# A change to a kernel

A Trainium2 kernel in raw Bass. Each change is traced through the code before it is run; then its result is given, and at the end why.

## The inputs

From the reference program:

~~~python
kernel_name = 'mk_hybrid_d1_jaxref_r4_de6e15'
~~~

The reference program's inputs, by name, type and shape:

~~~text
L0_attn_a_x: float32 [8, 512, 256]
L0_attn_a_ln1_g: float32 [256]
L0_attn_a_ln1_b: float32 [256]
L0_attn_a_ln2_g: float32 [256]
L0_attn_a_ln2_b: float32 [256]
L0_attn_a_rms_w: float32 [256]
L0_attn_a_in_proj_w: float32 [256, 512]
L0_attn_a_conv_w: float32 [256, 4]
L0_attn_a_conv_b: float32 [256]
L0_attn_a_x_proj_w: float32 [256, 96]
L0_attn_a_dt_proj_w: float32 [64, 256]
L0_attn_a_dt_proj_b: float32 [256]
L0_attn_a_A_log: float32 [256, 16]
L0_attn_a_D_param: float32 [256]
L0_attn_a_out_proj_w: float32 [256, 256]
L0_attn_a_ffn_w1: float32 [256, 1024]
L0_attn_a_ffn_b1: float32 [1024]
L0_attn_a_ffn_w2: float32 [1024, 256]
L0_attn_a_ffn_b2: float32 [256]
L0_attn_b_w_att_val: float32 [16, 16, 16]
L0_attn_b_wv_w: float32 [256, 256]
L0_attn_b_wv_b: float32 [256]
L0_attn_b_out_w: float32 [256, 256]
L0_attn_b_out_b: float32 [256]
L0_ffn_wf: float32 [256, 256]
L0_ffn_uf: float32 [256, 256]
L0_ffn_bf: float32 [256]
L0_ffn_wi: float32 [256, 256]
L0_ffn_ui: float32 [256, 256]
L0_ffn_bi: float32 [256]
L0_ffn_wc: float32 [256, 256]
L0_ffn_uc: float32 [256, 256]
L0_ffn_bc: float32 [256]
L0_ffn_wo: float32 [256, 256]
L0_ffn_uo: float32 [256, 256]
L0_ffn_bo: float32 [256]
L0_ffn_in_c: float32 [256]
~~~

## The kernel

This version passes the check below. Parts that the changes do not touch are left out, as marked.

~~~python
import numpy as np
import concourse.bass as bass
from concourse import mybir
from contextlib import ExitStack
F32 = mybir.dt.float32
BF16 = mybir.dt.bfloat16
ALU = mybir.AluOpType
ACT = mybir.ActivationFunctionType
AXIS = mybir.AxisListType
P = 128
D = 256
NB, L = 8, 512
NT = L // P
NF = D // P
NS = 16
SG = 4
# ... lines 17 to 22 left out
NH, HD = 16, 16
HU = NH // 2
# ... lines 25 to 38 left out
NU = 2 * NB
NSC = HU * NT
# ... lines 41 to 43 left out
    def up(self, ins, by=1):
        ins.then_inc(self.sem, by)
        self.n += by
def first_uses():
    place, who = {}, []
    def use(engine, name, b, count):
        for k in range(count):
            place[name, b, k] = len(who)
            who.append(engine)
    for i in range(-2, NB + 2):
        mid, front, back, gate = (0 <= i + d < NB for d in (1, 2, -1, -2))
# ... lines 55 to 74 left out
        if gate:
            use("dve", "gc", i - 2, 2)
        if back:
            use("dve", "ffn_out", i - 1, 2)
        if gate:
            use("dve", "gf", i - 2, 2)
        if front:
            use("act", "fturn", i + 2, 2)
    return place, who
def second_uses():
    place, who = {}, []
    def use(name, engine):
        place[name] = len(who)
# ... lines 88 to 122 stand in the diff
    use(("on", u), "act")
    use(("o", last, 0), "dve")
    use(("o", last, 1), "dve")
    use(("gturn", last, 0), "act")
    use(("gturn", last, 1), "act")
    use(("gf", last, 1), "act")
    use(("xwo", last, 0), "dve")
    use(("xwo", last, 1), "dve")
    return place, who
def build(nc, t_in, out):
    ctx = ExitStack()
    with ctx:
        sem = lambda name: ctx.enter_context(nc.semaphore(name))
        psum = ctx.enter_context(nc.psum_tensor("psum", [P, 8, L], F32))
        bank = lambda i: psum[:, i, :]
        halves = lambda v: v.rearrange("p (u d) -> p u d", u=2)
        kn = lambda ap: ap.rearrange("(k p) n -> p k n", p=P)
        rows_of = lambda ap: ap.rearrange("t p d -> p t d")
        dram = lambda name, shape, dt: nc.dram_tensor(name, shape, dt, kind="Internal").ap()
# ... lines 142 to 146 left out
        x1_dram, x3_dram = (dram(f"x_after_{n}", (NB, NT, P, D), F32) for n in ("mamba", "attention"))
        xwo1_dram, xwo2_dram = (dram(f"xwo_{n}", (NB, NT, P, D), F32) for n in ("first", "second"))
# ... lines 149 to 157 left out
        tok = lambda v: v.rearrange("p (t d) -> p t d", t=NT)
        feat = lambda v: v.rearrange("p (f t) -> p f t", f=NF)
# ... lines 160 to 175 left out
        over_tiles = lambda r: r.unsqueeze(1).to_broadcast([P, NT, D])
# ... lines 177 to 188 left out
        x_front, xi_pad = sb1("x_front", NT, D), sb1("xi_pad", NF, TAPS - 1 + L)
        sz = [sb1(f"sz{i}", NF, L) for i in range(2)]
        dbc, dd_out = sb1("dbc", L), sb1("dd_out", NF, 2, L)
        NSLOT = 6
        ddb = [sb1(f"ddb{i}", 2, L) for i in range(NSLOT)]
        bcb = [sb1(f"bcb{i}", 2, 2, L) for i in range(2)]
        dA = [psum[:, 2 * i:2 * i + 2, :] for i in range(2)]
        NHB = 8
        hb = [sb1(f"hb{i}", 2, L) for i in range(NHB)]
        T0, T1 = (sb1(f"front{i}", NT * D) for i in range(2))
        mid0, mid1 = (sb1(f"middle{i}", NT * D) for i in range(2))
# ... lines 200 to 206 stand in the diff
        mx = [sb2(f"mx{i}", NSC) for i in range(2)]
        nm, nm_parts = sb2("nm", P), sb2("nm_parts", 3, P, dt=BF16)
        rden = sb2("rden", NT, HU)
# ... lines 210 to 220 stand in the diff
        att = ExitStack()
        sb3 = lambda name, *shape, dt=F32: place(att, name, *shape, dt=dt)
        qp = [sb3(f"qp{i}", HU, L, dt=BF16) for i in range(3)]
        kp = [sb3(f"kp{i}", HU, L, dt=BF16) for i in range(3)]
        parts = [sb3(f"parts_sb{i}", 3, NF, L, dt=BF16) for i in range(2)]
        v_sb = [sb3(f"v_sb{i}", NT, NH, VW) for i in range(2)]
        att.close()
        out_x = [place(third, f"out_x{i}", NT, D) for i in range(NB - 1)]
        out_xwo = [place(third, f"out_xwo{i}", NT, D) for i in range(NB - 1)]
# ... lines 230 to 249 left out
        c2_init, x2_in, xwo_in = sem("c2_init"), [sem(f"x2_in{i}") for i in range(2)], [sem(f"xwo_in{i}") for i in range(2)]
        xc2_ok, th2_ok, x2_ok, a_var, a_rstd, xa_ok, x2b_ok = (sem(n) for n in ("xc2_ok", "th2_ok", "x2_ok", "a_var", "a_rstd", "xa_ok", "x2b_ok"))
        m2_pe, m2_act, m2_dve, cast_ok, sub_ok, v_ok = (sem(n) for n in ("m2_pe", "m2_act", "m2_dve", "cast_ok", "sub_ok", "v_ok"))
# ... lines 253 to 256 left out
        g_var, g_rstd, xr2_ok, p2_ok, c2_new = (sem(n) for n in ("g_var", "g_rstd", "xr2_ok", "p2_ok", "c2_new"))
        x3_sent, xwo2_sent = [sem(f"x3_sent{i}") for i in range(2)], [sem(f"xwo2_sent{i}") for i in range(2)]
# ... lines 259 to 284 left out
        def sp_first(e):
# ... lines 286 to 302 left out
            def bc_load(b, q):
# ... lines 304 to 306 left out
                src = bc_dram[b % 2].rearrange("(c s q g) t -> s q c (g t)", c=2, s=SG, q=2)
                for c in range(2):
                    e.dma_start(bcb[q][:, c].rearrange("p g t -> p (g t)"),
                                src[:, q, c].unsqueeze(0).to_broadcast([EB, SG, 2 * L])).then_inc(bc_in[q], 16)
            def dd_load(b, j):
# ... lines 312 to 318 left out
                e.dma_start(ddb[n % NSLOT], dd_dram[b % 2][j * EB:(j + 1) * EB].unsqueeze(1)
                            .to_broadcast([EB, SG, 2, L])).then_inc(dd_in[n % NSLOT], 16)
            for i in range(-2, NB + 2):
                s, mid, front, back, gate = (0 <= i + d < NB for d in (0, 1, 2, -1, -2))
# ... lines 323 to 333 left out
                if gate:
                    ring_out(e, "xwo", i - 2, 1)
                    e.dma_start(rows_of(xwo1_dram[i - 2]), tok(G2)).then_inc(xwo1_sent[(i - 2) % 2], 16)
# ... lines 337 to 346 left out
                if s:
# ... lines 348 to 351 left out
                    e.dma_start(xh_back, rows_of(xh_dram[i % 4])).then_inc(xh_back_in, 16)
# ... lines 353 to 367 left out
                if front:
# ... lines 369 to 372 left out
                    e.dma_start(rows_of(xh_dram[b % 4]), x_front).then_inc(xh_sent[b % 4], 16)
# ... lines 374 to 378 left out
                if back:
                    ring_out(e, "ffn_out", i - 1, 1)
                    e.dma_start(rows_of(x1_dram[i - 1]), x_back).then_inc(x1_sent[(i - 1) % 2], 16)
        def dve_first(e, own):
# ... lines 383 to 405 left out
            def first_front():
# ... lines 407 to 409 left out
                e.tensor_tensor(tok(T0), tok(T0), over_tiles(row("ln1_b")), ALU.add).then_inc(h_ok, 1)
                e.wait_ge(h_ok, 1)
                e.wait_ge(xn_ok, 1)
                e.tensor_tensor(x_front, x_front, tok(T0), ALU.add).then_inc(xh_ok, 1)
            def norm_moments(src, which, var):
                moments(src, bg_stats[which], bg_mv[which]).then_inc(var, 1)
# ... lines 416 to 462 left out
                own.up(e.scalar_tensor_tensor(bank(4), x, col("D", f), bank(4), ALU.mult, ALU.add))
# ... lines 464 to 466 left out
            def back_sum(b):
                e.wait_ge(xh_back_in, 16 * (b + 1))
                for u in range(2):
                    tiles = slice(2 * u, 2 * u + 2)
                    ring_done(e, "out", b, u)
                    e.tensor_tensor(xh_back[:, tiles, :], halves(ring("out", b, u)), xh_back[:, tiles, :], ALU.add).then_inc(r_dve, 1)
# ... lines 473 to 477 left out
            def back_new(b):
                e.wait_ge(xs_ok, b + 1)
                for u in range(2):
                    tiles = slice(2 * u, 2 * u + 2)
                    ring_done(e, "ffn_out", b, u)
                    e.tensor_tensor(x_back[:, tiles, :], halves(ring("ffn_out", b, u)), x_back[:, tiles, :], ALU.add).then_inc(r_dve, 1)
# ... lines 484 to 487 left out
            def gate_in(b):
                ring_out(e, "gi", b, 1)
                for f in range(NF):
                    e.wait_ge(gth_ok, 4 * b + f + 1)
                    e.scalar_tensor_tensor(feat(X1)[:, f, :], feat(X1)[:, f, :], 1.0, ring("gc", b, f), ALU.add, ALU.mult).then_inc(r_dve, 1)
            def gate_state(b):
# ... lines 494 to 498 left out
                for f in range(NF):
                    e.wait_ge(gth_ok, 4 * b + 3 + f)
                    e.scalar_tensor_tensor(c_state[:, f, :], ring("gf", b, f), 1.0, c_state[:, f, :], ALU.add, ALU.mult).then_inc(r_dve, 1)
# ... lines 502 to 506 left out
            for i in range(-1, NB + 2):
                s, mid, front, back, gate = (0 <= i + d < NB for d in (0, 1, 2, -1, -2))
# ... lines 509 to 539 left out
        def act_first(e, own):
# ... lines 541 to 624 left out
            def apply(src, dst, which, done):
                for t in range(NT):
                    ins = e.activation(dst[:, t, :], src[:, t, :], ACT.Identity, scale=bg_rs[which][:, t:t + 1], bias=bg_nb[which][:, t:t + 1])
                ins.then_inc(done, 1)
# ... lines 629 to 647 left out
            def gate_turned(b):
                for f in range(NF):
                    ring_done(e, "gturn", b, f)
                    e.activation(feat(X0)[:, f, :], ring("gturn", b, f), ACT.Copy).then_inc(r_act, 1)
            def gate_xwo(b):
                for u in range(2):
                    ring_done(e, "xwo", b, u)
                    e.activation(tok(G2)[:, 2 * u:2 * u + 2, :], halves(ring("xwo", b, u)), ACT.Copy).then_inc(r_act, 1)
            def gate_i(b):
                for f in range(NF):
                    ring_done(e, "gi", b, f)
                    e.activation(feat(X1)[:, f, :], ring("gi", b, f), ACT.Tanh, bias=half_bias[:, 2 + f:3 + f], scale=0.5).then_inc(r_act, 1)
            def gate_c(b):
                for f in range(NF):
                    ring_done(e, "gc", b, f)
                    e.activation(ring("gc", b, f), ring("gc", b, f), ACT.Tanh, bias=col("bc", f), scale=1.0).then_inc(gth_ok, 1)
            def gate_f(b):
                for f in range(NF):
                    ring_done(e, "gf", b, f)
                    e.activation(ring("gf", b, f), ring("gf", b, f), ACT.Tanh, bias=half_bias[:, f:f + 1], scale=0.5).then_inc(gth_ok, 1)
            for i in range(-2, NB + 2):
                s, mid, front, back, gate = (0 <= i + d < NB for d in (0, 1, 2, -1, -2))
# ... lines 670 to 728 left out
        def pool_first(e, own):
# ... lines 730 to 760 left out
            def front_scale(b):
# ... lines 762 to 764 left out
                e.tensor_tensor(tok(T0), tok(T0), over_tiles(row("ln1_b")), ALU.add).then_inc(h_ok, 1)
            def front_sum(b):
                e.wait_ge(h_ok, b + 1)
                e.wait_ge(xn_ok, b + 1)
                e.tensor_tensor(x_front, x_front, tok(T0), ALU.add).then_inc(xh_ok, 1)
# ... lines 770 to 796 left out
            for i in range(-2, NB + 2):
                s, mid, front, back, gate = (0 <= i + d < NB for d in (0, 1, 2, -1, -2))
# ... lines 799 to 830 left out
        def pe_first(e):
            e.wait_ge(w_small, 64)
            def turn(src, f, to):
# ... lines 834 to 844 left out
            def turned(name, b, src):
                for f in range(NF):
                    ring_free(e, name, b, f)
                    turn(tok(src), f, ring(name, b, f)).then_inc(r_pe, 1)
            def front(b):
# ... lines 850 to 902 left out
            def gate_turn(b):
                e.wait_ge(xr_ok, b + 1)
                turned("gturn", b, G0)
            def gate_xwo(b):
                if b == 0:
                    e.wait_ge(w_gate, 64)
                ring_out(e, "gturn", b, 1)
                for u in range(2):
                    ring_free(e, "xwo", b, u)
                    token_product(ring("xwo", b, u), u, feat(X0), wo).then_inc(r_pe, 1)
# ... lines 913 to 965 left out
        PLACE, WHO = second_uses()
        LAST_BANKS = (0, 1, 5, 6, 7)
        misc = lambda name: bank(2 + PLACE[name] % 3)
        def misc_done(e, name):
            e.wait_ge(m2_pe, PLACE[name] + 1)
        def misc_out(e, name):
            k = PLACE[name]
            if WHO[k] == "act":
                e.wait_ge(m2_act, WHO[:k + 1].count("act"))
            else:
                e.wait_ge(m2_dve, WHO[:k + 1].count("dve"))
# ... lines 977 to 983 left out
        def scores_at(p, s):
            u, n = (p + 1, 16 + s) if s < 16 else (p + 2, s - 16)
            return (u, n) if 0 <= u < NU else None
        def sp_second(e):
            e.wait_ge(yT_ok, 2 * NB)
            e.wait_ge(xh_sent[(NB - 1) % 4], 16 * ((NB - 1) // 4 + 1))
            e.dma_start(w_v, kn(t_in["w_v"])).then_inc(w_att, 16)
            e.dma_start(att_rows, t_in["att_rows"].partition_broadcast(P)).then_inc(w_att, 16)
            e.dma_start(w_o, kn(t_in["w_o"])).then_inc(w_att, 16)
            e.dma_start(w_q, t_in["w_q"].rearrange("p (f m) -> p f m", f=NF)).then_inc(w_att, 16)
            def x_load(b):
# ... lines 995 to 1002 stand in the diff
                i = b % 2
                if b >= 2:
                    for u in (2 * b - 4, 2 * b - 3):
# ... lines 1006 to 1015 left out
            def fetch(u):
                b, f, s = u // 2, u % 2, u % 3
                if u >= 3:
                    e.wait_ge(st_pe, NSC * (u - 2))
                for n, name, dst in ((1, "k", kp[s]), (0, "q", qp[s])):
                    e.wait_ge(part_sent[2 * n + b % 2], 96 * (b // 2 + 1))
                    r = 0
                    for cs in QK_ROWS[name]:
                        block = slice(r, r + len(cs) * HD)
# ... lines 1025 to 1030 stand in the diff
                b, odd = p // 2, p % 2
                if 0 <= p + 2 < NU:
                    fetch(p + 2)
                if odd and b + 2 < NB:
                    if b + 3 < NB and b + 3 >= 2:
# ... lines 1036 to 1044 stand in the diff
                    if u >= 2:
                        e.wait_ge(nm_in[(u - 2) % 3], 16 * ((u - 2) // 3 + 1))
                    e.dma_start(max_dram[u % 2].rearrange("c r t -> r c t"), nm_parts[0:NSC]).then_inc(nm_sent, 16)
                    e.wait_ge(nm_sent, 16 * (u + 1))
                    if u >= 3:
                        e.wait_ge(st_pe, NSC * (u - 2))
                    e.dma_start(qp[u % 3][NROW:NROW + 3, :, :],
                                max_dram[u % 2].rearrange("c (h r) t -> c h (r t)", h=HU)).then_inc(nm_in[u % 3], 16)
# ... lines 1053 to 1061 stand in the diff
                e.wait_ge(x3_sent[b % 2], 16 * (b // 2 + 1))
                e.dma_start(out_x[b], rows_of(x3_dram[b])).then_inc(out_in[b], 16)
                e.wait_ge(xwo2_sent[b % 2], 16 * (b // 2 + 1))
# ... lines 1065 to 1071 stand in the diff
        def dve_second(e, own):
            e.wait_ge(yT_ok, 2 * NB)
            e.wait_ge(w_att, 64)
            for u in range(2):
                e.wait_ge(cuo_pe, u + 1)
                e.tensor_tensor(cuo[:, 2 * u:2 * u + 2, :], halves(bank(5 + u)), att_rows[:, 2, :].unsqueeze(1).to_broadcast([P, 2, D]),
# ... lines 1078 to 1081 left out
            def spread(src, which, half):
                for t in (2 * half, 2 * half + 1):
                    ins = e.bn_stats(stats[which][:, t, :], src[:, t, :])
                own.up(ins)
            def spread_end(which, var):
                e.wait_ge(own.sem, own.n)
                for t in range(NT):
                    ins = e.bn_aggr(mv[which][:, t, :], stats[which][:, t, :])
                own.up(ins)
                e.wait_ge(own.sem, own.n)
                e.tensor_scalar(rstd[which].unsqueeze(2), mv[which][:, :, 1:2], EPS, None, ALU.add).then_inc(var, 1)
            def apply(src, dst, which, half):
                for t in (2 * half, 2 * half + 1):
                    ins = e.tensor_scalar(dst[:, t, :], src[:, t, :], mv[which][:, t, 0:1], rstd[which][:, t:t + 1],
                                          ALU.subtract, ALU.mult)
                return ins
# ... lines 1098 to 1125 left out
            def divide(u, k):
                misc_done(e, ("ends", u, k))
                p5 = misc(("ends", u, k)).rearrange("p (t h e) -> p t h e", t=2, e=VW)
                own.up(e.reciprocal(rden[:, 2 * k:2 * k + 2, :].unsqueeze(3), p5[:, :, :, HD:HD + 1]))
                e.wait_ge(own.sem, own.n)
                if u > 0:
                    misc_done(e, ("on", u - 1))
                for t in (2 * k, 2 * k + 1):
                    ins = e.tensor_tensor(on[:, t, :].rearrange("p (h e) -> p h e", e=HD), p5[:, t % 2, :, 0:HD],
                                          rden[:, t, :].unsqueeze(2).to_broadcast([P, HU, HD]), ALU.mult)
                ins.then_inc(m2_dve, 1)
            def x3_add(b, k):
                if k == 0:
# ... lines 1139 to 1161 stand in the diff
                    e.wait_ge(sub_ok, 2)
                    e.tensor_tensor(feat(H0), feat(A2), parts[0][:, 0, :, :], ALU.subtract).then_inc(sub_ok, 1)
                else:
                    e.wait_ge(cast_ok, 4)
# ... lines 1166 to 1177 stand in the diff
                    e.wait_ge(sub_ok, 1 if n else 3)
                elif n == 1:
                    src = feat(A1)
                    misc_out(e, ("turn", 0, 1))
                else:
                    src = feat(A2)
                    misc_out(e, ("q", 0, 1))
                e.tensor_copy(parts[n][:, c, :, :], src).then_inc(cast_ok, 1)
            def v_add(b, t):
                if b == 0 and t == 0:
                    e.wait_ge(set_v, 4)
                    e.wait_ge(w_att, 64)
                if b >= 2 and t == 0:
                    e.wait_ge(pv_pe, 8 * (2 * b - 2))
                misc_done(e, ("v", b, t // 2))
                ps = halves(misc(("v", b, t // 2)))
                ins = e.tensor_tensor(v_sb[b % 2][:, t, :, 0:HD], ps[:, t % 2, :].rearrange("p (h e) -> p h e", e=HD),
                                      att_rows[:, 0, :].rearrange("p (h e) -> p h e", e=HD), ALU.add)
                if t % 2 == 1:
                    ins.then_inc(m2_dve, 1)
            def gate_p(b, f):
                misc_out(e, ("gi", b, f))
                misc_out(e, ("gc", b, f))
                e.scalar_tensor_tensor(feat(H0)[:, f, :], feat(H0)[:, f, :], 1.0, feat(H3)[:, f, :], ALU.add, ALU.mult).then_inc(p2_ok, 1)
# ... lines 1202 to 1208 left out
            def gate_state(b, f):
# ... lines 1210 to 1212 left out
                e.scalar_tensor_tensor(c_state[:, f, :], feat(H3)[:, f, :], 0.5, feat(H0)[:, f, :], ALU.mult, ALU.add).then_inc(c2_new, 1)
            for p in range(-4, NU):
                b, odd = p // 2, p % 2
                end, front, gate, out_, val = 0 <= p - 1 < NU, b + 2 < NB, 0 <= b - 1 < NB, 0 <= b - 1 < NB, 0 <= b + 1 < NB
                for s in range(NSC):
                    if scores_at(p, s):
                        top(p, s)
                    if s in (0, 1) and odd and front:
                        front_apply(b + 2, s)
                    if s == 0 and not odd and 0 <= b - 2 < NB:
                        gate_keep(b - 2, 1)
                    if s in (1, 2) and not odd and 0 <= b - 2 < NB:
# ... lines 1225 to 1260 stand in the diff
                if p == -3:
                    first_cast(1, 0)
                    first_cast(1, 1)
                    first_cast(0, 0)
# ... lines 1265 to 1267 left out
            last = NB - 1
            gate_keep(last - 1, 1)
            gate_state(last - 1, 0)
            values_out(NU - 1, 1)
            gate_state(last - 1, 1)
# ... lines 1273 to 1280 left out
            for f in range(NF):
                e.wait_ge(last_act, 3 + f)
                e.scalar_tensor_tensor(feat(H0)[:, f, :], feat(H0)[:, f, :], 1.0, feat(H3)[:, f, :], ALU.add, ALU.mult).then_inc(p2_ok, 1)
# ... lines 1284 to 1294 left out
            def out_sum(b):
                if b == 0:
                    e.wait_ge(cuo_ok, 4)
                if b < last:
                    e.wait_ge(out_in[b], 32)
                    e.tensor_tensor(out_xwo[b], out_xwo[b], cuo, ALU.add).then_inc(out_dve, 1)
                else:
                    e.wait_ge(xwo2_sent[(b - 1) % 2], 16 * ((b - 1) // 2 + 1))
                    for k in range(2):
                        misc_done(e, ("xwo", b, k))
                        tiles = slice(2 * k, 2 * k + 2)
                        ins = e.tensor_tensor(tok(H2)[:, tiles, :], halves(misc(("xwo", b, k))), cuo[:, tiles, :], ALU.add)
# ... lines 1307 to 1313 stand in the diff
            for b in range(NB):
                if b + 2 < NB:
                    out_sum(b + 2)
                out_add(b)
        def act_second(e, own):
# ... lines 1319 to 1322 left out
            def weigh(p, s):
                n = NSC * p + s
                e.wait_ge(st_pe, n + 1)
                if n >= NPW:
                    e.wait_ge(pv_pe, (n - NPW) // 4 + 1)
                e.activation(pw[n % NPW], bank(5 + n % 2), ACT.Exp, scale=HD ** -0.5).then_inc(exp_ok, 1)
            def front_tanh(b):
                e.wait_ge(xc2_ok, b + 1)
                e.activation(xw[b % 2], xw[b % 2], ACT.Tanh).then_inc(th2_ok, 1)
            def front_turned(b, f):
# ... lines 1333 to 1336 left out
                e.activation(feat(A1)[:, f, :], misc(("turn", b, f)), ACT.Copy).then_inc(m2_act, 1)
            def front_q(b, f):
# ... lines 1339 to 1341 left out
                e.activation(feat(A2)[:, f, :], misc(("q", b, f)), ACT.Copy).then_inc(m2_act, 1)
            def cast(b, n, c, f):
                if c == 0:
                    src = feat(A1 if n else A2)
                    misc_out(e, ("turn" if n else "q", b, f))
                else:
                    src = feat(A0)
# ... lines 1349 to 1355 left out
            def on_out(u):
# ... lines 1357 to 1359 left out
                e.activation(oT[:, u % 2, :], misc(("on", u)), ACT.Copy).then_inc(m2_act, 1)
            def gate_turned(b, f):
                misc_done(e, ("gturn", b, f))
                e.activation(feat(H1)[:, f, :], misc(("gturn", b, f)), ACT.Copy).then_inc(m2_act, 1)
            def gate_xwo(b, k):
                if b > 0:
                    e.wait_ge(xwo2_sent[(b - 1) % 2], 16 * ((b - 1) // 2 + 1))
                misc_done(e, ("xwo", b, k))
                e.activation(tok(H2)[:, 2 * k:2 * k + 2, :], halves(misc(("xwo", b, k))), ACT.Copy).then_inc(m2_act, 1)
            def gate_act(b, f, name, dst, scale, bias):
# ... lines 1370 to 1374 left out
                e.activation(feat(dst)[:, f, :], misc((name, b, f)), ACT.Tanh, bias=bias(f), scale=scale).then_inc(m2_act, 1)
            bias_i, bias_c, bias_f = lambda f: half_bias[:, 2 + f:3 + f], lambda f: col("bc", f), lambda f: half_bias[:, f:f + 1]
            for p in range(-4, NU):
                b, odd = p // 2, p % 2
                end, front, gate = 0 <= p - 1 < NU, b + 2 < NB, 0 <= b - 1 < NB
                split = odd and front and b + 2 > 0
                for s in range(NSC):
                    if 0 <= p < NU:
                        weigh(p, s)
                    if s == 1 and odd and gate:
                        gate_act(b - 1, 0, "gi", H0, 0.5, bias_i)
                    if s == 5 and odd and gate:
# ... lines 1387 to 1393 stand in the diff
                    if s in (13, 14) and odd and front:
                        front_q(b + 2, s - 13)
                    if s in (15, 16) and split:
                        cast(b + 2, 1, 1, s - 15)
                    if s == 17 and odd and gate:
                        gate_act(b - 1, 0, "gc", H3, 1.0, bias_c)
                    if s in (18, 19) and split:
                        cast(b + 2, 0, 0, s - 18)
                    if s == 19 and not odd and front:
                        front_tanh(b + 2)
                    if s == 22 and odd and gate:
# ... lines 1405 to 1414 stand in the diff
            on_out(NU - 1)
            for f in range(NF):
                gate_turned(last, f)
            for n, (dst, scale, bias) in enumerate([(H0, 0.5, bias_i), (H3, 1.0, bias_c), (H3, 0.5, bias_f)]):
                for f in range(NF):
                    if n == 2:
                        e.wait_ge(p2_ok, 2 * last + f + 1)
# ... lines 1422 to 1424 left out
                    else:
                        misc_done(e, ("gf", last, 1))
                        e.activation(feat(dst)[:, f, :], misc(("gf", last, 1)), ACT.Tanh, bias=bias(f), scale=scale).then_inc(m2_act, 1)
# ... lines 1428 to 1431 left out
        def pool_second(e, own):
# ... lines 1433 to 1435 left out
            for i in range(2):
                e.wait_ge(set_v, i + 1)
                e.memset(v_sb[i][:, :, :, HD:HD + 1], 1.0).then_inc(set_v, 1)
# ... lines 1439 to 1454 left out
            def front_xw(b):
                if b == 1:
                    e.wait_ge(sub_ok, 4)
                e.wait_ge(xwo_in[b % 2], 16 * (b // 2 + 1))
                e.tensor_tensor(xw[b % 2], xw[b % 2], cuo, ALU.add).then_inc(xc2_ok, 1)
# ... lines 1460 to 1472 stand in the diff
                    if n:
                        misc_done(e, ("turn", b, 1))
                    else:
                        e.wait_ge(sub_ok, 4 * b + 2)
                    e.tensor_tensor(feat(A0), feat(A1 if n else A2), parts[n][:, 0, :, :], ALU.subtract).then_inc(sub_ok, 1)
                else:
                    e.wait_ge(cast_ok, 4 * b + (2 if n else 4))
                    e.tensor_tensor(parts[n][:, 2, :, :], feat(A0), parts[n][:, 1, :, :], ALU.subtract).then_inc(sub_ok, 1)
            for p in range(-4, NU):
                b, odd = p // 2, p % 2
                front, gate = b + 2 < NB, not odd and 0 <= b - 1 < NB
                if not odd and front and b + 2 > 0:
# ... lines 1485 to 1504 left out
        def pe_second(e):
            def turn(src, f, to):
# ... lines 1507 to 1533 left out
            def max_turn(u):
                e.wait_ge(max_dve, used.n - 1 if u + 1 < NU else used.n)
# ... lines 1536 to 1547 left out
            def values(u, g):
                b, f, q, kt = u // 2, u % 2, g // 4, g % 4
                e.wait_ge(exp_ok, NSC * u + 4 * g + 4)
                if g == 0:
                    misc_out(e, ("v", b, 1))
                if kt == 0 and 2 * u + q > 0:
                    e.wait_ge(ot_ok, 2 * u + q)
                for hh in range(4):
                    ins = e.matmul(bank(7)[hh * VW:(hh + 1) * VW, :], v_sb[b % 2][:, kt, f * HU + q * 4 + hh, :],
                                   pw[(NSC * u + 4 * g + hh) % NPW], start=kt == 0, stop=kt == NT - 1)
                ins.then_inc(pv_pe, 1)
            def end_turn(u, k):
                e.wait_ge(ot_ok, 2 * u + 2)
                misc_free(e, ("ends", u, k))
                for t in (2 * k, 2 * k + 1):
                    for q in range(2):
                        at = (t % 2 * 2 + q) * P
                        ins = e.transpose(misc(("ends", u, k))[:, at:at + P], ot[u % 2][:, q, t * P:(t + 1) * P], ident)
                ins.then_inc(m2_pe, 1)
# ... lines 1567 to 1572 left out
            def token_tile(name, b, t, lhsT, rhs):
                k = t // 2
                if t % 2 == 0:
                    misc_free(e, (name, b, k))
                ins = product(halves(misc((name, b, k)))[:, t % 2, :], [(lhsT[:, j, t * P:(t + 1) * P], rhs[:, j, :]) for j in range(NF)])
                if t % 2 == 1:
                    ins.then_inc(m2_pe, 1)
            def end_out(b, t):
                if t == 0:
                    misc_out(e, ("on", 2 * b + 1))
                token_tile("o", b, t, oT, w_o)
            def front_turn(b, f):
                e.wait_ge(xa_ok, 2 * b + 2)
                misc_free(e, ("turn", b, f))
                turn(tok(A0), f, misc(("turn", b, f))).then_inc(m2_pe, 1)
            def front_q(b, f):
                misc_out(e, ("turn", b, 1))
                misc_free(e, ("q", b, f))
                product(misc(("q", b, f)), [(w_q[:, f, :], feat(A1)[:, f, :])]).then_inc(m2_pe, 1)
            def gate_turn(b, f):
                e.wait_ge(xr2_ok, 2 * b + 2)
                misc_free(e, ("gturn", b, f))
                turn(tok(H0), f, misc(("gturn", b, f))).then_inc(m2_pe, 1)
            def gate_xwo(b, t):
                if t == 0:
                    misc_out(e, ("gturn", b, 1))
                token_tile("xwo", b, t, feat(H1), wo)
            def gate_term(b, name, g, f, k):
                if k == 0:
                    if b == 0:
# ... lines 1603 to 1614 stand in the diff
                for s in range(NSC):
                    if 0 <= p < NU:
                        shifted(p, s)
                    if scores_at(p, s):
                        score(p, s)
# ... lines 1620 to 1654 stand in the diff
                        gate_term(b - 1, "gi", 1, 0, s - 29)
            last, u = NB - 1, NU - 1
            def last_state(n):
                if n == 0:
                    e.wait_ge(c2_new, 2 * last)
                    e.wait_ge(max_dve, used.n)
                to, w = gate_bank(n)
                for k in range(NF):
                    e.matmul(to, uh[:, k, w], c_state[:, k, :], start=k == 0, stop=False)
            def gate_bank(n):
# ... lines 1665 to 1670 stand in the diff
            last_state(0)
            last_state(1)
            end_on(u)
            last_state(2)
            for t in range(NT):
                end_out(last, t)
            last_state(3)
            last_state(4)
            gate_turn(last, 0)
            gate_turn(last, 1)
            misc_free(e, ("gf", last, 1))
# ... lines 1682 to 1689 left out
                token_tile("xwo", last, t, feat(H1), wo)
# ... lines 1691 to 1716 left out
def kernel(**inputs):
# ... lines 1718 to 1730 left out
    att_rows = np.stack([g("wv_b"), g("out_b"), f("bo")])
# ... lines 1732 to 1753 left out
~~~

## The check

Each version is built for the chip and then run in the instruction-level simulator with its race detector on. The run must end, and the outputs must be finite and agree with the reference within bounds. A version can fail by a data race, a semaphore race, a deadlock, NaN or inf, wrong values, a read of memory that it has not written, or a refusal by the build. The simulator fills memory that was never written with NaN and refuses most reads of bytes that still belong to an earlier tile. The race detector takes semaphore waits and drains, with what follows from them, as order. Queue order serves between TensorE's matmuls and transposes, except in the row-tile case below; on another engine it does not order a compute instruction's write after an earlier compute instruction's read, whatever the distance. It also counts as data races, when nothing orders them, two engines on one PSUM bank and 32-partition quadrant, reads included; two matmuls from different row tiles of one tiling mode into one bank and quadrant; and two Pool instructions in which different Q7 cores both read or both write the same 16 partitions, the cores being counted from each operand's start partition. A wait on an engine's compute instruction covers its earlier compute instructions. Most reads of SBUF or PSUM bytes last written under another tensor's name are refused, padding included.

## Change 1, to the kernel above

~~~diff
--- before.py
+++ after.py
@@ -88,35 +88,48 @@
         who.append(engine)
     for p in range(-4, NU):
         b, odd = p // 2, p % 2
-        end, front, gate = 0 <= p - 1 < NU, odd and b + 2 < NB, 0 <= b - 1 < NB
-        if odd and gate:
-            use(("gi", b - 1, 1), "act")
-        if end:
-            use(("ends", p - 1, 0), "dve")
-            use(("ends", p - 1, 1), "dve")
-        if front:
-            use(("turn", b + 2, 0), "act")
-            use(("turn", b + 2, 1), "act")
-        if end:
-            use(("on", p - 1), "act")
-        if front:
-            use(("q", b + 2, 0), "act")
-            use(("q", b + 2, 1), "act")
-        if odd and gate:
-            for name in ("gc", "gf"):
-                use((name, b - 1, 0), "act")
-                use((name, b - 1, 1), "act")
-        if not odd and end:
-            use(("o", b - 1, 0), "dve")
-            use(("o", b - 1, 1), "dve")
-        if not odd and 0 <= b + 1 < NB:
-            use(("v", b + 1, 0), "dve")
-            use(("v", b + 1, 1), "dve")
-        if not odd and gate:
-            for name in ("gturn", "xwo"):
-                use((name, b - 1, 0), "act")
-                use((name, b - 1, 1), "act")
-            use(("gi", b - 1, 0), "act")
+        end, front, gate, v = 0 <= p - 1 < NU, b + 2 < NB, 0 <= b - 1 < NB, 0 <= b + 1 < NB
+        if odd:
+            if gate:
+                use(("gi", b - 1, 1), "act")
+            if end:
+                use(("ends", p - 1, 0), "dve")
+                use(("ends", p - 1, 1), "dve")
+            if front:
+                use(("turn", b + 2, 0), "act")
+                use(("turn", b + 2, 1), "act")
+            if p == NU - 1:
+                use(("xwo", b - 1, 0), "act")
+            if end:
+                use(("on", p - 1), "act")
+            if p == NU - 1:
+                use(("xwo", b - 1, 1), "act")
+            if front:
+                use(("q", b + 2, 0), "act")
+                use(("q", b + 2, 1), "act")
+            if gate:
+                for name in ("gc", "gf"):
+                    use((name, b - 1, 0), "act")
+                    use((name, b - 1, 1), "act")
+        else:
+            if 0 <= b - 2 < NB:
+                use(("xwo", b - 2, 0), "act")
+                use(("xwo", b - 2, 1), "act")
+            if v:
+                use(("v", b + 1, 0), "dve")
+            if end:
+                use(("ends", p - 1, 0), "dve")
+                use(("ends", p - 1, 1), "dve")
+            if v:
+                use(("v", b + 1, 1), "dve")
+            if end:
+                use(("on", p - 1), "act")
+                use(("o", b - 1, 0), "dve")
+                use(("o", b - 1, 1), "dve")
+            if gate:
+                use(("gturn", b - 1, 0), "act")
+                use(("gturn", b - 1, 1), "act")
+                use(("gi", b - 1, 0), "act")
     last, u = NB - 1, NU - 1
     use(("ends", u, 0), "dve")
     use(("ends", u, 1), "dve")
@@ -200,7 +213,7 @@
         first.close()
         second = ExitStack()
         sb2 = lambda name, *shape, dt=F32: place(second, name, *shape, dt=dt)
-        NPW = 10
+        NPW = 12
         pw = [sb2(f"pw{i}", L) for i in range(NPW)]
         ot = [sb2(f"ot{i}", 2, L) for i in range(2)]
         on, oT = sb2("on", NT, HU * HD), sb2("oT", NF, L)
@@ -210,11 +223,13 @@
         H0, H1, H2, H3 = (sb2(f"second{i}", NT * D) for i in range(4))
         A0, A1 = (sb2(f"attend{i}", NT * D) for i in range(2))
         back_words = NF * D + NF * HID + HID // P * D + 2 * NT * D + 2 * NF * L + 7 * NT * D
-        filler = sb2("filler", back_words - NPW * L - 4 * L - NT * HU * HD - NF * L - 2 * NSC - P - 3 * P // 2 - NT * HU - 6 * NT * D)
+        back_used = NPW * L + 4 * L + NT * HU * HD + NF * L + 2 * NSC + P + 3 * P // 2 + NT * HU + 6 * NT * D
+        filler = sb2("filler", max(0, back_words - back_used)) if back_words > back_used else None
+        x2_more = sb2("x2_3", NT, D)
         w_v, w_o, w_q = sb2("w_v", NF, D), sb2("w_o", NF, D), sb2("w_q", NF, P)
         att_rows, cuo = sb2("att_rows", len(ATT_ROWS), D), sb2("cuo", NT, D)
         x2 = [sb2(f"x2_{i}", NT, D) for i in range(3)]
-        xs = [sb2(f"xs{i}", NT, D) for i in range(2)]
+        x2.append(x2_more)
         xw = [sb2(f"xw{i}", NT, D) for i in range(2)]
         A2 = sb2("attend2", NT * D)
         third = ExitStack()
@@ -995,8 +1010,11 @@
                 i = b % 2
                 if b >= 2:
                     e.wait_ge(x2_ok, b - 1)
+                if b >= 4:
+                    e.wait_ge(xr2_ok, 2 * (b - 3))
+                    e.wait_ge(x3_sent[i], 16 * ((b - 4) // 2 + 1))
                 e.wait_ge(x1_sent[i], 16 * (b // 2 + 1))
-                e.dma_start(xs[i], rows_of(x1_dram[b])).then_inc(x2_in[i], 16)
+                e.dma_start(x2[b % 4], rows_of(x1_dram[b])).then_inc(x2_in[i], 16)
                 e.wait_ge(xwo1_sent[i], 16 * (b // 2 + 1))
                 e.dma_start(xw[i], rows_of(xwo1_dram[b])).then_inc(xwo_in[i], 16)
             def send(b, n, c):
@@ -1025,6 +1043,9 @@
                         e.dma_start(dst[block], part_dram[b % 2][n, f, cs[0]:cs[-1] + 1].rearrange("c e h t -> (c e) h t")
                                     ).then_inc(qk_in[s], 16)
                         r = block.stop
+            def xwo_store(b):
+                misc_out(e, ("xwo", b, 1))
+                e.dma_start(rows_of(xwo2_dram[b]), tok(H2)).then_inc(xwo2_sent[b % 2], 16)
             x_load(0)
             x_load(1)
             for p in range(-4, NU):
@@ -1036,9 +1057,11 @@
                         x_load(b + 3)
                     for c in range(3):
                         send(b + 2, 1, c)
+                if not odd and 0 <= b - 2 < NB:
+                    xwo_store(b - 2)
                 if not odd and 0 <= b - 1 < NB:
                     misc_out(e, ("o", b - 1, 1))
-                    e.dma_start(rows_of(x3_dram[b - 1]), x2[(b - 1) % 3]).then_inc(x3_sent[(b - 1) % 2], 16)
+                    e.dma_start(rows_of(x3_dram[b - 1]), x2[(b - 1) % 4]).then_inc(x3_sent[(b - 1) % 2], 16)
                 if 0 <= p + 1 < NU:
                     u = p + 1
                     e.wait_ge(nm_ok, u + 1)
@@ -1053,9 +1076,7 @@
                 if odd and b + 2 < NB:
                     for c in range(3):
                         send(b + 2, 0, c)
-                if not odd and 0 <= b - 1 < NB:
-                    misc_out(e, ("xwo", b - 1, 1))
-                    e.dma_start(rows_of(xwo2_dram[b - 1]), tok(H2)).then_inc(xwo2_sent[(b - 1) % 2], 16)
+            xwo_store(NB - 2)
             e.wait_ge(pv_pe, 8 * NU)
             e.wait_ge(x2_ok, NB)
             for b in range(NB - 1):
@@ -1065,7 +1086,7 @@
                 e.dma_start(out_xwo[b], rows_of(xwo2_dram[b])).then_inc(out_in[b], 16)
             for b in range(NB):
                 e.wait_ge(out_ok, b + 1)
-                src = out_x[b] if b < NB - 1 else x2[b % 3]
+                src = out_x[b] if b < NB - 1 else x2[b % 4]
                 e.dma_start(out[b].rearrange("(t p) d -> p t d", p=P), src).then_inc(out_sent[b % 2], 16)
             for i in range(2):
                 e.wait_ge(out_sent[i], 16 * NB // 2)
@@ -1139,23 +1160,23 @@
                     e.wait_ge(x2b_ok, b + 1)
                 tiles = slice(2 * k, 2 * k + 2)
                 misc_done(e, ("o", b, k))
-                ins = e.tensor_tensor(x2[b % 3][:, tiles, :], halves(misc(("o", b, k))), x2[b % 3][:, tiles, :], ALU.add)
+                ins = e.tensor_tensor(x2[b % 4][:, tiles, :], halves(misc(("o", b, k))), x2[b % 4][:, tiles, :], ALU.add)
                 ins.then_inc(m2_dve, 1)
             def x3_stats(b, k):
                 misc_out(e, ("o", b, k))
-                spread(x2[b % 3], 1, k)
+                spread(x2[b % 4], 1, k)
             def x3_apply(b, k):
                 e.wait_ge(g_rstd, b + 1)
                 if b > 0:
                     e.wait_ge(c2_new, 2 * b)
-                apply(x2[b % 3], tok(H0), 1, k).then_inc(xr2_ok, 1)
+                apply(x2[b % 4], tok(H0), 1, k).then_inc(xr2_ok, 1)
             def first_x2():
                 e.wait_ge(cuo_ok, 2)
                 e.wait_ge(xwo_in[0], 16)
                 e.tensor_tensor(xw[0], xw[0], cuo, ALU.add).then_inc(xc2_ok, 1)
                 e.wait_ge(th2_ok, 1)
                 e.wait_ge(x2_in[0], 16)
-                e.tensor_tensor(x2[0], xs[0], xw[0], ALU.add).then_inc(x2_ok, 1)
+                e.tensor_tensor(x2[0], x2[0], xw[0], ALU.add).then_inc(x2_ok, 1)
             def first_sub(c):
                 if c == 1:
                     e.wait_ge(cast_ok, 3)
@@ -1166,12 +1187,12 @@
                     e.tensor_tensor(parts[0][:, 2, :, :], feat(H0), parts[0][:, 1, :, :], ALU.subtract).then_inc(sub_ok, 1)
             def front_stats(b, k):
                 e.wait_ge(x2_ok, b + 1)
-                spread(x2[b % 3], 0, k)
+                spread(x2[b % 4], 0, k)
             def front_apply(b, k):
                 e.wait_ge(a_rstd, b + 1)
                 if b > 0:
                     e.wait_ge(sub_ok, 4 * b)
-                apply(x2[b % 3], tok(A0), 0, k).then_inc(xa_ok, 1)
+                apply(x2[b % 4], tok(A0), 0, k).then_inc(xa_ok, 1)
             def first_cast(n, c):
                 if c:
                     src = feat(A0 if n else H0)
@@ -1225,36 +1246,36 @@
                         gate_state(b - 2, s - 1)
                     if s == 3 and end:
                         values_out(p - 1, 1)
-                    if s in (6, 7) and end:
-                        divide(p - 1, s - 6)
-                    if s in (13, 15) and not odd and gate:
-                        x3_add(b - 1, (s - 13) // 2)
-                    if s in (14, 16) and not odd and gate:
-                        x3_stats(b - 1, (s - 14) // 2)
+                    if s == 7 and not odd and val:
+                        v_add(b + 1, 0)
+                        v_add(b + 1, 1)
+                    if s in ((6, 7) if odd else (8, 9)) and end:
+                        divide(p - 1, s - (6 if odd else 8))
+                    if s in (13, 14) and not odd and val:
+                        v_add(b + 1, s - 11)
+                    if s in (15, 17) and not odd and gate:
+                        x3_add(b - 1, (s - 15) // 2)
+                    if s in (16, 19) and not odd and gate:
+                        x3_stats(b - 1, (s - 16) // 3)
                     if s == 17 and 0 <= p + 1 < NU:
                         minus(p + 1)
-                    if s == 17 and not odd and gate:
-                        spread_end(1, g_var)
                     if s in (18, 19) and 0 <= p + 1 < NU:
                         minus_part(p + 1, s - 17)
-                    if s in (18, 19) and not odd and val:
-                        v_add(b + 1, s - 18)
                     if s == 19 and odd and gate:
                         gate_p(b - 1, 0)
                     if s == 20 and 0 <= p < NU:
                         values_out(p, 0)
-                    if s in (21, 22) and not odd and gate:
-                        x3_apply(b - 1, s - 21)
-                    if s == 23 and not odd and val:
-                        v_add(b + 1, 2)
-                        v_add(b + 1, 3)
+                    if s == 21 and not odd and gate:
+                        spread_end(1, g_var)
                     if s == 23 and odd and gate:
                         gate_p(b - 1, 1)
-                    if s in (25, 26) and not odd and front:
-                        if b + 2 == 0 and s == 25:
+                    if s in (24, 25) and not odd and gate:
+                        x3_apply(b - 1, s - 24)
+                    if s in (26, 27) and not odd and front:
+                        if b + 2 == 0 and s == 26:
                             first_x2()
-                        front_stats(b + 2, s - 25)
-                    if s == 27 and not odd and front:
+                        front_stats(b + 2, s - 26)
+                    if s == 28 and not odd and front:
                         spread_end(0, a_var)
                     if s == 28 and odd and gate:
                         gate_keep(b - 1, 0)
@@ -1307,7 +1328,7 @@
                     ins.then_inc(out_dve, 1)
             def out_add(b):
                 e.wait_ge(out_tanh, b + 1)
-                x, y = (out_x[b], out_xwo[b]) if b < last else (x2[b % 3], tok(H2))
+                x, y = (out_x[b], out_xwo[b]) if b < last else (x2[b % 4], tok(H2))
                 e.tensor_tensor(x, x, y, ALU.add).then_inc(out_ok, 1)
             out_sum(0)
             out_sum(1)
@@ -1387,7 +1408,11 @@
                         gate_act(b - 1, 1, "gi", H0, 0.5, bias_i)
                     if s in (8, 9) and odd and front:
                         front_turned(b + 2, s - 8)
-                    if s == 10 and end:
+                    if s in (2, 5) and not odd and 0 <= b - 2 < NB:
+                        gate_xwo(b - 2, (s - 2) // 3)
+                    if s in (9, 13) and p == NU - 1:
+                        gate_xwo(b - 1, (s - 9) // 4)
+                    if s == (10 if odd else 12) and end:
                         on_out(p - 1)
                     if s in (11, 12) and split:
                         cast(b + 2, 1, 0, s - 11)
@@ -1405,10 +1430,8 @@
                         gate_act(b - 1, 1, "gc", H3, 1.0, bias_c)
                     if s in (23, 24) and split:
                         cast(b + 2, 0, 1, s - 23)
-                    if s in (24, 25) and not odd and gate:
-                        gate_turned(b - 1, s - 24)
-                    if s in (27, 29) and not odd and gate:
-                        gate_xwo(b - 1, (s - 27) // 2)
+                    if s in (27, 28) and not odd and gate:
+                        gate_turned(b - 1, s - 27)
                     if s in (26, 30) and odd and gate:
                         gate_act(b - 1, (s - 26) // 4, "gf", H3, 0.5, bias_f)
             last = NB - 1
@@ -1460,13 +1483,10 @@
             def front_x2(b):
                 e.wait_ge(th2_ok, b + 1)
                 e.wait_ge(x2_in[b % 2], 16 * (b // 2 + 1))
-                if b >= 3:
-                    e.wait_ge(xr2_ok, 2 * (b - 2))
-                    e.wait_ge(x3_sent[(b - 3) % 2], 16 * ((b - 3) // 2 + 1))
-                e.tensor_tensor(x2[b % 3], xs[b % 2], xw[b % 2], ALU.add).then_inc(x2_ok, 1)
+                e.tensor_tensor(x2[b % 4], x2[b % 4], xw[b % 2], ALU.add).then_inc(x2_ok, 1)
             def front_bias(b):
                 e.wait_ge(xa_ok, 2 * b + 2)
-                e.tensor_tensor(x2[b % 3], x2[b % 3], over_tiles(att_rows[:, 1, :]), ALU.add).then_inc(x2b_ok, 1)
+                e.tensor_tensor(x2[b % 4], x2[b % 4], over_tiles(att_rows[:, 1, :]), ALU.add).then_inc(x2b_ok, 1)
             def sub(b, n, c):
                 if c == 1:
                     e.wait_ge(cast_ok, 4 * b + (1 if n else 3))
@@ -1603,12 +1623,15 @@
                         e.wait_ge(c2_init, 1 + NF)
                     else:
                         e.wait_ge(c2_new, 2 * b)
+                    if name == "gi" and f == 0:
+                        misc_out(e, ("gturn", b, 1))
                     misc_free(e, (name, b, f))
                 w = slice(g * D + f * P, g * D + (f + 1) * P)
                 l, r = (wx[:, k, w], feat(H1)[:, k, :]) if k < 2 else (uh[:, k - 2, w], c_state[:, k - 2, :])
                 ins = e.matmul(misc((name, b, f)), l, r, start=k == 0, stop=k == 3)
                 if k == 3:
                     ins.then_inc(m2_pe, 1)
+            xwo_at, v_at = {0: 0, 1: 1, 3: 2, 4: 3}, {5: 0, 6: 1, 9: 2, 12: 3}
             for p in range(-4, NU):
                 b, odd = p // 2, p % 2
                 end, front, gate = 0 <= p - 1 < NU, odd and b + 2 < NB, 0 <= b - 1 < NB
@@ -1620,35 +1643,41 @@
                     if s == 17 and 0 <= p + 1 < NU:
                         max_turn(p + 1)
                     if s == 2 and end:
+                        values(p - 1, 6)
                         values(p - 1, 7)
-                    if s % 4 == 2 and s >= 6 and 0 <= p < NU:
-                        values(p, (s - 6) // 4)
+                    if s in (10, 18, 26) and 0 <= p < NU:
+                        values(p, (s - 10) // 4)
+                        values(p, (s - 10) // 4 + 1)
                     if s == 0 and odd and gate:
                         gate_term(b - 1, "gi", 1, 0, 3)
                     if 1 <= s < 5 and odd and gate:
                         gate_term(b - 1, "gi", 1, 1, s - 1)
-                    if s in (5, 6) and end:
-                        end_turn(p - 1, s - 5)
+                    if s in xwo_at and not odd and 0 <= b - 2 < NB:
+                        gate_xwo(b - 2, xwo_at[s])
+                    if s in v_at and not odd and 0 <= b + 1 < NB:
+                        token_tile("v", b + 1, v_at[s], feat(A1), w_v)
+                    if s in ((5, 6) if odd else (7, 8)) and end:
+                        end_turn(p - 1, s - (5 if odd else 7))
                     if s in (7, 8) and front:
                         front_turn(b + 2, s - 7)
-                    if s == 9 and end:
+                    if s in (7, 8) and p == NU - 1:
+                        gate_xwo(b - 1, s - 7)
+                    if s == (9 if odd else 11) and end:
                         end_on(p - 1)
+                    if s in (11, 12) and p == NU - 1:
+                        gate_xwo(b - 1, s - 9)
                     if s in (11, 12) and front:
                         front_q(b + 2, s - 11)
-                    if 11 <= s < 15 and not odd and end:
-                        end_out(b - 1, s - 11)
+                    if 13 <= s < 17 and not odd and end:
+                        end_out(b - 1, s - 13)
                     if 13 <= s < 17 and odd and gate:
                         gate_term(b - 1, "gc", 2, 0, s - 13)
-                    if 15 <= s < 19 and not odd and 0 <= b + 1 < NB:
-                        token_tile("v", b + 1, s - 15, feat(A1), w_v)
                     if 18 <= s < 22 and odd and gate:
                         gate_term(b - 1, "gc", 2, 1, s - 18)
-                    if s in (23, 24) and not odd and gate:
-                        gate_turn(b - 1, s - 23)
+                    if s in (26, 27) and not odd and gate:
+                        gate_turn(b - 1, s - 26)
                     if 22 <= s < 26 and odd and gate:
                         gate_term(b - 1, "gf", 0, 0, s - 22)
-                    if 25 <= s < 29 and not odd and gate:
-                        gate_xwo(b - 1, s - 25)
                     if 26 <= s < 30 and odd and gate:
                         gate_term(b - 1, "gf", 0, 1, s - 26)
                     if 29 <= s and not odd and gate:
@@ -1665,6 +1694,7 @@
                 f, g = n % 2, (1, 2, 0)[n // 2]
                 to = bank(LAST_BANKS[n]) if n < 5 else misc(("gf", last, 1))
                 return to, slice(g * D + f * P, g * D + (f + 1) * P)
+            values(u, 6)
             values(u, 7)
             end_turn(u, 0)
             end_turn(u, 1)
~~~

### Trace

1. The hunks in order.
- `second_uses`: new order of `misc` uses (banks 2 to 4), with `xwo` one even phase later.
- `NPW` 10 to 12. The filler becomes optional, `x2_3` is added after it, and `xs` goes.
- `x_load` writes `x2[b % 4]` and gains waits on `xr2_ok` and `x3_sent`.
- SP: `xwo_store(b - 2)`, one more after the loop, and `x2[... % 4]`.
- DVE: `% 4` throughout. `first_x2` adds in place; `v_add`, `divide`, x3 and stats steps move.
- ACT: `gate_xwo`, `on_out` and `gate_turned` move.
- Pool: `front_x2` adds in place and loses its `xr2_ok` and `x3_sent` waits.
- PE: `values` goes in pairs; `xwo`, `v`, `ends`, `on`, `o` and `gturn` move; `gi` gains a wait on `gturn`; the tail gains `values(u, 6)`.

2. Does the ACT and DVE release order match `WHO`? In an even phase ACT does xwo0 (s=2), xwo1 (5), on (12), gturn (27, 28), then gi0 at s=1 of the odd phase. DVE does v0 (7), ends (8, 9), v1 (13, 14), o (15, 17). Phase 15 on ACT is gi0, gi1, xwo0 (9), on (10), xwo1 (13), gc. All agree with the list.

3. Does PE's completion order match `PLACE`? Even phase: v0 at s=6, ends at 7 and 8, v tile 2 at 9, `end_on` at 11, v tile 3 at 12. The list has v1 before on, but PE increments `m2_pe` for on first. So `misc_done(("v", b, 1))` can be met before tile 3 is written. This occurs for p = 2 to 12.
- DVE reads v1 at s=13, after `top(p, 13)`. PE issues `score(p, 13)` at s=13, after v tile 3. A wait in `top` for its score would cover tile 3. The body of `top` is left out, but it consumes that score, so no fault is shown.
- ACT's wait for on is met only at s=12, which is late but safe. PE tile 3 waits on nothing, so no cycle forms.

4. Do the three banks cycle without deadlock? The even order is xwo0, xwo1, v0, ends0, ends1, v1, on, o0, o1, gturn0, gturn1, gi0. v1 needs v0 out (DVE s=7), on needs ends0 (DVE s=8), o1 needs v1 (DVE s=14), and gi0 needs o1 (DVE s=17). In phase 15 xwo0 needs gi1 (ACT s=5) and gf0 needs xwo1 (ACT s=13). Each is released by an earlier step.

5. Does the 12-deep `pw` ring close? `weigh` n=12 waits for group 0, issued at PE s=10. n=20 waits for group 2 at PE s=18, and before that PE needs exps only up to about n=16, which wait for group 1. n=28 waits for group 4 at s=26. n=36 waits for group 6 at the next s=2. Group 4 needs `ot_ok` from DVE s=20, after groups 0 to 3 at s=18. It closes.

6. `H1` and `H2` with the late xwo: for p=4, xwo(0) reads `H1` at s=0 to 4. ACT rewrites `H1` at s=27 after gturn, which PE issues later. ACT's write to `H2` waits for `xwo2_sent` of the previous block, so every store on that semaphore is observed before the next. The wait for block 6 asks for 16*4=64 after four stores. It closes.

7. Placement. `back_used` grows by 1024 words, to 16288 words. `HID` is left out, so the exact overlap cannot be formed. Behind the small buffers one tile replaces two, so the region does not outgrow the old one. The buffers behind the boundary come after `yT_ok` and `xh_sent`. The order against the last `G2` store depends on left-out lines.

8. Reuse of `x2[b % 4]`. `x_load(4)` at p=3 waits for `x2_ok` >= 3, `xr2_ok` >= 2 and `x3_sent[0]` >= 16. These come from `x3_apply(0)` at p=2, s=24 and 25, and from the store SP issued at p=2. `x_load(7)` at p=9 waits for `xr2_ok` >= 8 and `x3_sent[1]` >= 32, which is block 3. The DVE reads and the DMA read of the old slot are covered. Pool's in-place add waits for `x2_in`. The data reuse closes.

9. Which wait went with Pool's removed block? Before, `front_x2(b)` for b=3 to 7 waited for `x3_sent[(b - 3) % 2]`, so blocks 0, 1, 2, 3 and 4 were each seen landed. `front_x2(7)` waited for `x3_sent[0]` >= 48, block 4. DVE's `front_stats(7)` waited for `x2_ok` >= 8, and the store of block 6 at p=14 followed DVE's o(6). Store 4 was therefore complete before store 6 was issued.

10. The new waits come from `x_load(4)` to `x_load(7)`, which cover blocks 0, 1, 2 and 3. Is block 4 still seen before store 6?
- SP issues store 4 at p=10 on `x3_sent[0]`, taking it from 32 to 48.
- SP issues store 6 at p=14 on the same semaphore, taking it from 48 to 64.
- Between them the printed SP lines wait on `("o", ...)`, `nm_ok`, `nm_in`, `nm_sent`, `st_pe`, `part_sent` and `xwo` uses. There is no `x_load(8)`, and no printed line waits for `x3_sent[0]` >= 48.
- `misc_out(("o", 6, 1))` follows DVE work on slot 2, and slot 0 is not rewritten. Nothing observes store 4's completion.

11. The consumer: after the loop SP runs `e.wait_ge(x3_sent[b % 2], 16 * (b // 2 + 1))` and then reads `x3_dram[b]`. For b=4 the value is 48, with store 4 and store 6 both unobserved and each adding up to 16. The Trainium skill's DMA page says engines finish independently, two DMAs in flight sharing one semaphore can meet such a wait early, and issue order on one queue is not completion order. So increments of store 6 can meet the wait meant for store 4.

12. Other parity: blocks 1, 3 and 5 are on `x3_sent[1]`. Block 3 is observed by `x_load(7)` at p=9, and only store 5 follows at p=12, so its wait at 48 is unambiguous. For b=2, the wait for 32 was already observed by `x_load(6)`. Only block 4 against block 6 is exposed.

13. `g_rstd`: `g_var` moves to s=21. ACT's printed steps hold no wait on `g_var`, so its score pipeline is not held up. Pool has no per-score steps in its printed lines, and `x3_apply` at s=24 leaves room. No cycle is visible.

14. Weighing: the v1/on count inversion is covered if `top` waits for its score, and the region shift has no shown fault. The lost observation of store 4 does not depend on timing luck for a detector of semaphore order: the wait for 48 on `x3_sent[0]` has two unordered DMAs behind it on every schedule. The forecast is a semaphore race at SP's final load of `x3_dram[4]`, with the rest of the pipeline running through before it.

Verdict before the run: it fails with a semaphore race (chance of passing: 9 in 100).

### Result

The version passed the check. It also gave the right result on a Trainium2 chip.

## Why change 1 passed

A near version failed with a data race:

~~~text
RaceCondition: Single-core race (core 0)
READ(second1) without proper synchronization with prior op WRITE(second1) which is Activation instruction #880, but this READ is only synchronized with Activation instructions through #879.
Prior Instruction I-2952 : ACT Activation wait:S[m2_pe]>=27 out=[dt.float32@second1_set:[[1024, 128], [1, 512]]] in=[dt.float32@psum_set+2048:[[4096, 128], [1, 512]], 0, 1, 0] func=ActivationFunctionType.Copy  update:S[m2_act]++1
[cut]
~~~

From that version to this one:

~~~diff
--- before.py
+++ after.py
@@ -1624,4 +1624,6 @@
                     else:
                         e.wait_ge(c2_new, 2 * b)
+                    if name == "gi" and f == 0:
+                        misc_out(e, ("gturn", b, 1))
                     misc_free(e, (name, b, f))
                 w = slice(g * D + f * P, g * D + (f + 1) * P)
~~~

The place that the near version breaks is `H1`. Before the change, `gate_xwo` ran on PE ahead of the `gi` terms, and its `misc_out(e, ("gturn", b, 1))` ordered both against ACT's copies into `feat(H1)`. The change moves `xwo` to the next even phase, so `gi` term 0 at s=29 becomes the first reader. `misc_free` for `gi` 0 concerns the use three places back, `("o", b - 1, 1)` in phase terms, which DVE releases. It says nothing about ACT. The added `if name == "gi" and f == 0: misc_out(e, ("gturn", b, 1))` restores the wait, and later PE readers follow it.

The near version lacks just those two lines. Its message names an ACT Copy into `second1` with `S[m2_pe]>=27`. Counting `second_uses` gives `("gturn", 0, 0)` place 26, so 27 is its `misc_done`, and 26 % 3 = 2 is bank 4, matching `psum_set+2048` counted in elements. The unsynchronized reader is likely the `gi` matmul with k=0 for block 0.

The deciding rule is the checker's, shown by the message: a read of what another engine wrote needs a wait that covers the producing write. The skill's picture of unsynchronized engines makes the missing wait a hazard on the chip too.

The trace in hindsight. Steps 10, 11 and 14 are wrong, and so is the last sentence of step 12, "Only block 4 against block 6 is exposed", which rests on step 10. Step 10 listed `nm_sent` and still concluded "Nothing observes store 4's completion". After store 4, SP issues the `max_dram` store and runs `e.wait_ge(nm_sent, 16 * (u + 1))`. Both sides of that DMA have slowest size NSC = 32, so by the DMA page k is 16. The page also says an increment lands only after every earlier write of its SDMA engine, across queues. The full count therefore implies that store 4 has landed, before store 6 is issued. That the checker credits this is likely, not shown. Step 11 took "issue order on one queue is not completion order" without this part of the same page, and step 14 called the race certain.

No step tested the new `gi` wait. Step 1 listed it, and step 6 checked `H1` only for rewriting after `xwo`, not for `gi` reading it first.

Step 3 found a real inversion of v1 and on; its closure through `top` is likely, and the passing version has it.

To carry over. When a consumer is moved later, check whether it carried the producer wait for readers that now come first. Before claiming that a DMA is unobserved, check whether a later, fully awaited DMA with k = 16 on the same queue covers it.
